# A change to a kernel

A Trainium2 kernel in Tile for eight cores. Each change is traced through the code before it is run; then its result is given, and at the end why.

## The inputs

From the reference program:

~~~python
kernel_name = 'mk_xattn_ffn_d1_seqx_r8_bac557'
~~~

The reference program's inputs, by name, type and shape, before any split over the cores:

~~~text
x: bfloat16 [16, 56, 512]
ctx_4096: bfloat16 [16, 1500, 512]
L0_xattn_Wq: bfloat16 [512, 512]
L0_xattn_bq: bfloat16 [512]
L0_xattn_Wk: bfloat16 [512, 512]
L0_xattn_bk: bfloat16 [512]
L0_ffn_gate_w: bfloat16 [16, 512]
L0_ffn_bias: bfloat16 [16]
L0_ffn_Wg: bfloat16 [16, 256, 512]
L0_ffn_Wu: bfloat16 [16, 256, 512]
L0_ffn_Wd: bfloat16 [16, 512, 256]
L0_ffn_Sg: bfloat16 [256, 512]
L0_ffn_Su: bfloat16 [256, 512]
L0_ffn_Sd: bfloat16 [512, 256]
~~~

## The kernel

This version passes the check below.

~~~python
from concourse import bass, mybir
BF = mybir.dt.bfloat16
F32 = mybir.dt.float32
ACTF = mybir.ActivationFunctionType
ALU = mybir.AluOpType
AX = mybir.AxisListType
ENG = mybir.EngineType
GROUP = [list(range(8))]
SHARD = ("core_a", "core_b", "hbm")
T = 56
NT = 12
FULL = 11
REST = 92
EPS = 1e-5
def input_shard_spec():
    return {
        "x": (SHARD, None, None),
        "ctx_4096": (SHARD, None, None),
        "L0_ffn_Wg": (SHARD, None, None),
        "L0_ffn_Wu": (SHARD, None, None),
        "L0_ffn_Wd": (SHARD, None, None),
    }
def kernel(tc, ins, outs):
    nc = tc.nc
    out = outs[0]
    x, ctx = ins["x"], ins["ctx_4096"]
    Wq, bq, Wk = ins["L0_xattn_Wq"], ins["L0_xattn_bq"], ins["L0_xattn_Wk"]
    gw, gb = ins["L0_ffn_gate_w"], ins["L0_ffn_bias"]
    Wg, Wu, Wd = ins["L0_ffn_Wg"], ins["L0_ffn_Wu"], ins["L0_ffn_Wd"]
    Sg, Su, Sd = ins["L0_ffn_Sg"], ins["L0_ffn_Su"], ins["L0_ffn_Sd"]
    with tc.sbuf_pool(name="sb", bufs=1) as sb, tc.sbuf_pool(name="wk", bufs=3) as wk, \
            tc.psum_pool(name="ptr", bufs=4) as ptr, tc.psum_pool(name="ps", bufs=2) as pS, \
            tc.psum_pool(name="pc", bufs=2) as pC:
        def st(shape, dt, name):
            return sb.tile(shape, dt, name=name)
        def bank(pool, name, dt=F32):
            return pool.tile([128, 512 if dt == F32 else 1024], dt, name=name, tag="t")
        xall = [st([128, 8, 4, T], BF, f"xall{b}") for b in range(2)]
        cwall = [st([128, 8, T], BF, f"cwall{b}") for b in range(2)]
        recv0 = st([128, 8, 4, T], BF, "recv0")
        recv1 = [st([128, 8, 2, T], BF, f"recv1{h}") for h in range(2)]
        gat0 = st([T, 8, 512], BF, "gat0")
        gat1 = [st([T, 8, 256], BF, f"gat1{h}") for h in range(2)]
        nc.scalar.preload_act_table_set("natural_log_exp_and_others")
        epst = st([128, 1], F32, "epst")
        onesb = st([128, 128], BF, "onesb")
        meanb = st([128, 128], BF, "meanb")
        ident = st([128, 128], BF, "ident")
        hot = st([128, 16, 128], BF, "hot")
        bqz = st([128, 512], BF, "bqz")
        diag = [st([128, T], BF, f"diag{b}") for b in range(2)]
        scx = [st([T, 20], F32, f"scx{b}") for b in range(2)]
        nc.vector.memset(onesb[:], 1.0)
        nc.vector.memset(bqz[:], 0.0)
        nc.vector.memset(epst[:], EPS)
        nc.gpsimd.affine_select(out=ident[:], in_=onesb[:], pattern=[[-1, 128]], compare_op=ALU.is_equal, fill=0.0, base=0, channel_multiplier=1)
        nc.vector.memset(meanb[:], 1.0 / 512)
        nc.gpsimd.memset(hot[:], 1.0)
        for b in range(2):
            nc.vector.memset(diag[b][:], 0.0)
            nc.vector.memset(cwall[b][:], 0.0)
            nc.vector.memset(scx[b][:], 1e30)
        nc.gpsimd.affine_select(out=hot[:], in_=hot[:], pattern=[[-1, 16], [0, 128]], compare_op=ALU.is_equal, fill=0.0, base=0, channel_multiplier=1)
        sel = st([128, 2, 128], BF, "sel")
        pid = nc.gpsimd.partition_id()
        nc.gpsimd.tensor_copy(sel[:], hot[:, bass.ds(pid * 2, 2), :])
        xs = st([112, 512], BF, "xs")
        nc.sync.dma_start(out=xs[:], in_=x[:, :, :].rearrange("b t d -> (b t) d"))
        wq = st([128, 4, 512], BF, "wq")
        nc.sync.dma_start(out=wq[:], in_=Wq[:, :].rearrange("(k p) d -> p k d", p=128))
        wkk = st([128, 4, 512], BF, "wkk")
        nc.sync.dma_start(out=wkk[:], in_=Wk[:, :].rearrange("(k p) d -> p k d", p=128))
        cx = []
        for b in range(2):
            c = st([128, NT, 512], BF, f"cx{b}")
            main = ctx[b, 0:FULL * 128, :].rearrange("(p i) d -> p i d", i=FULL)
            r0 = FULL * 128
            for lo, hi in ((0, 3), (3, 5), (5, 7), (7, 9), (9, 11)):
                nc.sync.dma_start(out=c[:, lo + 1:hi + 1, :], in_=main[:, lo:hi, :])
                if lo == 0:
                    nc.sync.dma_start(out=c[0:80, 0, :], in_=ctx[b, r0:r0 + 80, :])
                    nc.sync.dma_start(out=c[80:92, 0, :], in_=ctx[b, r0 + 80:r0 + 92, :])
            cx.append(c)
        nc.scalar.dma_start(out=bqz[0:1, :], in_=bq[:].rearrange("(o d) -> o d", o=1))
        gws = st([16, 512], BF, "gws")
        nc.scalar.dma_start(out=gws[:], in_=gw[:, :])
        gbb = st([T, 16], BF, "gbb")
        nc.scalar.dma_start(out=gbb[:], in_=gb[:].rearrange("(o e) -> o e", o=1).to_broadcast((T, 16)))
        wraw = {}
        for e in range(2):
            for nm, w in (("g", Wg), ("u", Wu)):
                t = st([128, 2, 512], BF, f"w{nm}{e}")
                nc.sync.dma_start(out=t[:], in_=w[e].rearrange("(i p) h -> p i h", p=128))
                wraw[nm, e] = t
        for e in range(2):
            t = st([128, 4, 256], BF, f"wd{e}")
            nc.sync.dma_start(out=t[:], in_=Wd[e].rearrange("(k p) i -> p k i", p=128))
            wraw["d", e] = t
        for nm, w in (("g", Sg), ("u", Su)):
            t = st([128, 2, 512], BF, f"s{nm}")
            nc.sync.dma_start(out=t[:], in_=w[:, :].rearrange("(i p) h -> p i h", p=128))
            wraw[nm, 2] = t
        t = st([128, 4, 256], BF, "sd")
        nc.sync.dma_start(out=t[:], in_=Sd[:, :].rearrange("(k p) i -> p k i", p=128))
        wraw["d", 2] = t
        flip = [0]
        def evac(dst, src, on=None):
            flip[0] ^= 1
            if on == "v" or on is None and flip[0]:
                nc.vector.tensor_copy(dst, src)
            else:
                nc.scalar.copy(dst, src)
        def transposes(dst, srcs, rows=128, on=None):
            ps = bank(ptr, "tr", BF)
            v = ps[:, 0:len(srcs) * rows].rearrange("p (n r) -> p n r", r=rows)
            for i, s in enumerate(srcs):
                nc.tensor.transpose(v[:, i, :], s, ident[0:rows, 0:rows])
            evac(dst, v, on)
        with tc.collective(replica_groups=GROUP, sems=10, shared_outs=[
                xall[0][:], xall[1][:], cwall[0][0:16], cwall[1][0:16], recv0[:], recv1[0][:], recv1[1][:], gat0[:], gat1[0][:], gat1[1][:]]) as cc, \
                tc.manual_schedule(engines={ENG.PE, ENG.Activation, ENG.DVE}):
            sems = list(cc.sems)
            bs = st([112, 6], F32, "bs1")
            mv = st([112, 2], F32, "mv1")
            nc.vector.bn_stats(bs[:], xs[:])
            nc.vector.bn_aggr(mv[:], bs[:])
            rs = st([112, 1], F32, "rs1")
            nc.scalar.activation(rs[:], mv[:, 1:2], ACTF.Ln, bias=epst[0:112])
            nc.scalar.activation(rs[:], rs[:], ACTF.Exp, scale=-0.5)
            xn = st([112, 512], BF, "xn1")
            nc.vector.tensor_scalar(xn[:], xs[:], mv[:, 0:1], rs[:], ALU.subtract, ALU.mult)
            scr = bank(pC, "scr")
            def warm(n):
                for _ in range(n):
                    nc.tensor.matmul(scr[:], onesb[:], onesb[:].unsqueeze(1).to_broadcast((128, 4, 128)), start=True, stop=True)
            warm(5)
            xT = st([128, 4, 112], BF, "xT")
            transposes(xT[:], [xs[:, k * 128:(k + 1) * 128] for k in range(4)], 112, "s")
            warm(3)
            xnT = st([128, 4, 112], BF, "xnT1")
            transposes(xnT[:], [xn[:, k * 128:(k + 1) * 128] for k in range(4)], 112, "v")
            wqT = st([128, 4, 512], BF, "wqT")
            for d in range(4):
                transposes(wqT[:, :, d * 128:(d + 1) * 128], [wq[:, d, k * 128:(k + 1) * 128] for k in range(4)], on="vs"[d % 2])
            cT = [st([128, NT, 4, 128], BF, f"cT{b}") for b in range(2)]
            rows = [REST] + [128] * FULL
            def ctx_tile(b, j, on):
                r = rows[j]
                ps = bank(ptr, "tr", BF)
                v = ps[:, 0:512].rearrange("p (k r) -> p k r", k=4)
                for k in range(4):
                    nc.tensor.transpose(v[:, k, 0:r], cx[b][0:r, j, k * 128:(k + 1) * 128], ident[0:r, 0:r])
                evac(cT[b][:, j, :, 0:r], v[:, :, 0:r], on)
            def project(dst, w, src, bias, scale):
                for h in range(2):
                    P = bank(pC, "pq")
                    for d in (2 * h, 2 * h + 1):
                        o = P[:, (d % 2) * 112:(d % 2 + 1) * 112]
                        for k in range(4):
                            nc.tensor.matmul(o, w[:, k, d * 128:(d + 1) * 128], src[:, k, :], start=(k == 0), stop=(k == 3 and not bias))
                        if bias:
                            nc.tensor.matmul(o, bqz[:, d * 128:(d + 1) * 128], onesb[:, 0:112], start=False, stop=True)
                    v = P[:, 0:224].rearrange("p (k t) -> p k t", k=2)
                    if h == 0:
                        nc.vector.tensor_scalar(dst[:, 0:2], v, scale, None, ALU.mult)
                    else:
                        nc.scalar.activation(dst[:, 2:4], v, ACTF.Copy, scale=scale)
            qT = st([128, 4, 112], BF, "qT")
            project(qT, wqT, xnT, True, 1.0)
            ctx_tile(0, 1, "v")
            ctx_tile(0, 2, "s")
            ctx_tile(0, 3, "v")
            q2 = st([128, 4, 112], BF, "q2")
            project(q2, wkk, qT, False, 512.0 ** -0.5)
            S = {}
            pm = [[st([128, T], BF, f"pm{b}{h}") for h in range(2)] for b in range(2)]
            def score(b, *js):
                for j in js:
                    h = j // 6
                    first = j in (1, 6)
                    if first:
                        S[b, h] = bank(pS, f"S{b}{h}")
                    o = (j % 6) * T
                    for k in range(4):
                        nc.tensor.matmul(S[b, h][0:rows[j], o:o + T], cT[b][:, j, k, 0:rows[j]], q2[:, k, b * T:(b + 1) * T],
                                         start=(first and k == 0), stop=False, skip_group_check=True)
            def tile_max(b, h, lo, hi, dst):
                nc.vector.tensor_reduce(dst[:], S[b, h][:, lo * T:hi * T].rearrange("p (i t) -> p t i", t=T), AX.X, ALU.max)
            def max_first(b):
                tile_max(b, 0, 1, 6, pm[b][0])
                nc.vector.tensor_tensor(pm[b][0][0:REST], pm[b][0][0:REST], S[b, 0][0:REST, 0:T], ALU.max)
            def max_second(b):
                tile_max(b, 1, 0, 4, pm[b][1])
                nc.vector.tensor_tensor(pm[b][0][:], pm[b][0][:], pm[b][1][:], ALU.max)
            def max_third(b):
                tile_max(b, 1, 4, 6, pm[b][1])
                nc.vector.tensor_tensor(pm[b][0][:], pm[b][0][:], pm[b][1][:], ALU.max)
            def row_max(b):
                pt = bank(pC, "pt", BF)
                nc.tensor.transpose(pt[0:T, 0:128], pm[b][0][:], ident[:])
                mx = st([T, 1], F32, f"mx{b}")
                nc.vector.tensor_reduce(mx[:], pt[0:T, 0:128], AX.X, ALU.max)
                nc.vector.tensor_scalar(diag[b][0:T, :], ident[0:T, 0:T], mx[:], -1.0, ALU.mult, ALU.mult)
            at = [st([128, NT, T], BF, f"at{b}") for b in range(2)]
            def exps(b):
                d = diag[b][:].unsqueeze(1)
                S0, S1 = S[b, 0], S[b, 1]
                nc.tensor.matmul(S0[:, T:6 * T], onesb[:], d.to_broadcast((128, 5, T)), start=False, stop=False, skip_group_check=True)
                nc.tensor.matmul(S0[0:REST, 0:T], onesb[:, 0:REST], diag[b][:], start=False, stop=True, skip_group_check=True)
                nc.tensor.matmul(S1[:, 0:6 * T], onesb[:], d.to_broadcast((128, 6, T)), start=False, stop=True, skip_group_check=True)
                nc.scalar.activation(at[b][:, 1:6, :], S0[:, T:6 * T].rearrange("p (i t) -> p i t", t=T), ACTF.Exp)
                nc.scalar.activation(at[b][0:REST, 0, :], S0[0:REST, 0:T], ACTF.Exp)
                return nc.scalar.activation(at[b][:, 6:12, :], S1[:, 0:6 * T].rearrange("p (i t) -> p i t", t=T), ACTF.Exp)
            A = {}
            def attend(b, js):
                if 1 in js:
                    A[b] = bank(pC, f"A{b}")
                for j in js:
                    r = rows[j]
                    for dk in range(5):
                        lhs = cx[b][0:r, j, dk * 128:(dk + 1) * 128] if dk < 4 else onesb[0:r, :]
                        nc.tensor.matmul(A[b][:, dk * T:(dk + 1) * T], lhs, at[b][0:r, j, :], start=(j == 1 and dk == 0), stop=(j == 11 and dk == 4), skip_group_check=True)
            x2T = [st([128, 4, T], F32, f"x2T{b}") for b in range(2)]
            xn2 = [st([128, 4, T], BF, f"xn2{b}") for b in range(2)]
            xlo = [st([128, 4, T], BF, f"xlo{b}") for b in range(2)]
            sq = [st([128, 2, 4, T], BF, f"sq{b}") for b in range(2)]
            def residual(b):
                rc = st([128, T], F32, f"rc{b}")
                nc.vector.reciprocal(rc[:], A[b][:, 4 * T:5 * T])
                tmp = st([128, 4, T], F32, f"tmp{b}")
                nc.vector.tensor_tensor(tmp[:], A[b][:, 0:4 * T].rearrange("p (k t) -> p k t", k=4), rc[:].unsqueeze(1).to_broadcast((128, 4, T)), ALU.mult)
                nc.vector.tensor_tensor(x2T[b][:], tmp[:], xT[:, :, b * T:(b + 1) * T], ALU.add)
                nc.scalar.activation(sq[b][:, 1], x2T[b][:], ACTF.Square)
                nc.vector.tensor_copy(sq[b][:, 0], x2T[b][:])
            st2 = {}
            def norm2_stats(b):
                pst = bank(pC, f"pst{b}")
                for j in range(2):
                    for k in range(4):
                        nc.tensor.matmul(pst[:, j * T:(j + 1) * T], meanb[:], sq[b][:, j, k, :], start=(j == 0 and k == 0), stop=(j == 1 and k == 3), skip_group_check=True)
                st2[b] = pst
            def norm2_out(b, between=None):
                pst = st2[b]
                m2 = st([128, 2, T], F32, f"m2{b}")
                nc.vector.tensor_copy(m2[:], pst[:, 0:2 * T].rearrange("p (j t) -> p j t", j=2))
                mn = m2[:, 0]
                vr = st([128, T], F32, f"vr{b}")
                nc.vector.tensor_tensor(vr[:], mn, mn, ALU.mult)
                nc.vector.tensor_tensor(vr[:], m2[:, 1], vr[:], ALU.subtract)
                nc.vector.tensor_scalar(vr[:], vr[:], 0.0, None, ALU.max)
                nc.scalar.activation(vr[:], vr[:], ACTF.Ln, bias=epst[:])
                nc.scalar.activation(vr[:], vr[:], ACTF.Exp, scale=-0.5)
                xc = st([128, 4, T], F32, f"xc{b}")
                nc.vector.tensor_tensor(xc[:], x2T[b][:], mn.unsqueeze(1).to_broadcast((128, 4, T)), ALU.subtract)
                if between:
                    between()
                rstd = vr[:].unsqueeze(1).to_broadcast((128, 4, T))
                nc.vector.tensor_tensor(xn2[b][:], xc[:], rstd, ALU.mult)
                n = cc.remote_dma_broadcast_einops(xall[b][:], xn2[b][:], remote_sem=sems[b], repeat="R p k t -> S p R k t")
                cc.wait_inc(sems[b], n, acquire=[xall[b][:]])
                nc.vector.tensor_tensor(xc[:], xc[:], rstd, ALU.mult)
                nc.vector.tensor_tensor(xlo[b][:], xc[:], xn2[b][:], ALU.subtract)
            gwT = st([128, 4, 16], BF, "gwT")
            lgs = {}
            def gate_mm(b):
                lg = lgs[b] = bank(pC, f"lg{b}")
                for h, src in enumerate((xn2[b], xlo[b])):
                    for k in range(4):
                        nc.tensor.matmul(lg[0:T, 0:16], src[:, k, :], gwT[:, k, :], start=(h == 0 and k == 0), stop=(h == 1 and k == 3))
            def gate(b):
                lg = lgs[b]
                th = st([T, 16], F32, f"th{b}")
                sc = scx[b]
                if b == 0:
                    nc.scalar.activation(th[:], lg[0:T, 0:16], ACTF.Exp, scale=-1.0)
                    nc.vector.tensor_scalar(th[:], th[:], 1.0, None, ALU.add)
                    nc.vector.reciprocal(th[:], th[:])
                else:
                    nc.scalar.activation(th[:], lg[0:T, 0:16], ACTF.Tanh, scale=0.5)
                    nc.vector.tensor_scalar(th[:], th[:], 0.5, 0.5, ALU.mult, ALU.add)
                nc.vector.tensor_tensor(sc[:, 0:16], th[:], gbb[:], ALU.add)
                m8 = st([T, 8], F32, f"m8{b}")
                nc.vector.max(m8[:], sc[:, 0:16])
                nc.vector.memset(m8[:, 4:8], 1e30)
                rep = st([T, 20], F32, f"rep{b}")
                nc.vector.match_replace(rep[:], m8[:], sc[:], 0.0)
                w = st([T, 16], F32, f"w{b}")
                ws = st([T, 1], F32, f"ws{b}")
                nc.vector.scalar_tensor_tensor(w[:], sc[:, 0:16], 1.0, rep[:, 0:16], ALU.mult, ALU.subtract, accum_out=ws[:])
                nc.vector.tensor_scalar(ws[:], ws[:], 1e-20, None, ALU.add)
                nc.vector.reciprocal(ws[:], ws[:])
                cw = st([T, 16], BF, f"cw{b}")
                nc.vector.tensor_scalar(cw[:], w[:], ws[:], None, ALU.mult)
                return cw
            def send_cw(b, cw):
                ps = bank(pC, "cwt", BF)
                nc.tensor.transpose(ps[0:16, 0:T], cw[:], ident[0:T, 0:T])
                cwT = st([16, T], BF, f"cwT{b}")
                nc.vector.tensor_copy(cwT[:], ps[0:16, 0:T])
                n = cc.remote_dma_broadcast_einops(cwall[b][0:16], cwT[:], remote_sem=sems[2 + b], repeat="R p t -> S p R t")
                cc.wait_inc(sems[2 + b], n, acquire=[cwall[b][0:16]])
            wT = {}
            todo = []
            for e in range(3):
                for nm in ("g", "u"):
                    wT[nm, e] = st([128, 4, 256], BF, f"w{nm}T{e}")
                wT["d", e] = st([128, 2, 512], BF, f"wdT{e}")
            def w_in(on, nm, e, i):
                transposes(wT[nm, e][:, :, i * 128:(i + 1) * 128], [wraw[nm, e][:, i, k * 128:(k + 1) * 128] for k in range(4)], on=on)
            def w_out(on, e, i):
                transposes(wT["d", e][:, i, :].rearrange("p (k r) -> p k r", k=4), [wraw["d", e][:, k, i * 128:(i + 1) * 128] for k in range(4)], on=on)
            for e in range(2):
                for nm in ("g", "u"):
                    for i in range(2):
                        todo.append((w_in, (nm, e, i)))
            for e in range(2):
                for i in range(2):
                    todo.append((w_out, (e, i)))
            for nm in ("g", "u"):
                for i in range(2):
                    todo.append((w_in, (nm, 2, i)))
            for i in range(2):
                todo.append((w_out, (2, i)))
            def fill(n, on):
                for c in range(n):
                    f, a = todo.pop(0)
                    f(on[c % len(on)], *a)
            cwB = {}
            def spread_cw(b):
                for e in range(2):
                    P = bank(pC, "cwp")
                    nc.tensor.matmul(P[:, 0:448], sel[:, e, :], cwall[b][:].rearrange("p r t -> p (r t)"), start=True, stop=True)
                    t = wk.tile([128, 448], BF, name="cwB", tag=f"cwB{e}")
                    nc.scalar.copy(t[:], P[:, 0:448])
                    cwB[b, e] = t
            z = [st([128, 4, 448], BF, f"z{b}") for b in range(2)]
            pend = {}
            def unit_mm(b, e, i):
                G, U = bank(ptr, "G"), bank(pS, "U")
                for P, nm in ((G, "g"), (U, "u")):
                    for k in range(4):
                        nc.tensor.matmul(P[:, 0:448], wT[nm, e][:, k, i * 128:(i + 1) * 128], xall[b][:, :, k, :], start=(k == 0), stop=(k == 3))
                s = wk.tile([128, 448], BF, name="s", tag="s")
                nc.scalar.activation(s[:], G[:, 0:448], ACTF.Silu)
                t = wk.tile([128, 448], BF, name="t", tag="tt", bufs=4)
                nc.vector.tensor_tensor(t[:], U[:, 0:448], s[:], ALU.mult)
                pend[b, e, i] = t
            def unit_cw(b, e, i):
                nc.vector.tensor_tensor(z[b][:, e * 2 + i, :], pend[b, e, i][:], cwB[b, e][:], ALU.mult)
            def down(b, k, dst):
                D = bank(ptr, "D")
                for j in range(4):
                    nc.tensor.matmul(D[:, 0:448], wT["d", j // 2][:, j % 2, k * 128:(k + 1) * 128], z[b][:, j, :], start=(j == 0), stop=(j == 3))
                evac(dst, D[:, 0:448].rearrange("p (r t) -> p r t", t=T))
            zs = [st([128, 2, T], BF, f"zs{b}") for b in range(2)]
            def shared(b):
                P = bank(pC, "sh")
                for j, nm in enumerate(("g", "u")):
                    for i in range(2):
                        o = (j * 2 + i) * T
                        for k in range(4):
                            nc.tensor.matmul(P[:, o:o + T], wT[nm, 2][:, k, i * 128:(i + 1) * 128], xn2[b][:, k, :], start=(j == 0 and i == 0 and k == 0), stop=(j == 1 and i == 1 and k == 3), skip_group_check=True)
                s = st([128, 2 * T], BF, f"shs{b}")
                nc.scalar.activation(s[:], P[:, 0:2 * T], ACTF.Silu)
                nc.vector.tensor_tensor(zs[b][:].rearrange("p i t -> p (i t)"), P[:, 2 * T:4 * T], s[:], ALU.mult)
            fo = [st([T, 512], BF, f"fo{b}") for b in range(2)]
            def finish(b, k0, n, src):
                O = bank(pC, "O")
                for k in range(n):
                    for i in range(2):
                        nc.tensor.matmul(O[:, k * T:(k + 1) * T], wT["d", 2][:, i, (k0 + k) * 128:(k0 + k + 1) * 128], zs[b][:, i, :], start=(k == 0 and i == 0), stop=False, skip_group_check=True)
                for r in range(8):
                    nc.tensor.matmul(O[:, 0:n * T], ident[:], src[:, r].rearrange("p k t -> p (k t)"), start=False, stop=(r == 7), skip_group_check=True)
                f = st([128, n, T], BF, f"f{b}{k0}")
                nc.vector.tensor_tensor(f[:], O[:, 0:n * T].rearrange("p (k t) -> p k t", t=T), x2T[b][:, k0:k0 + n, :], ALU.add)
                return f
            def token_major(b, k0, n, f):
                ps = bank(pC, "ot", BF)
                for k in range(n):
                    nc.tensor.transpose(ps[0:T, k * 128:(k + 1) * 128], f[:, k, :], ident[:])
                nc.vector.tensor_copy(fo[b][:, k0 * 128:(k0 + n) * 128], ps[0:T, 0:n * 128])
            def gather(b, lo, dst, s):
                n = dst.shape[2]
                inc = cc.remote_dma_broadcast_einops(dst[:], fo[b][:, lo:lo + n], remote_sem=s, repeat="R p d -> S p R d")
                cc.wait_inc(s, inc, acquire=[dst[:]])
                nc.sync.dma_start(out=out.rearrange("(r b) t d -> b t r d", b=2)[b][:, :, lo:lo + n], in_=dst[:])
            transposes(gwT[:], [gws[:, k * 128:(k + 1) * 128] for k in range(4)], 16, "s")
            ctx_tile(0, 0, "v")
            ctx_tile(0, 4, "s")
            ctx_tile(0, 5, "v")
            score(0, 1, 2, 3, 0)
            ctx_tile(0, 6, "s")
            ctx_tile(0, 7, "v")
            score(0, 4, 5)
            ctx_tile(0, 8, "v")
            ctx_tile(0, 9, "s")
            max_first(0)
            score(0, 6, 7)
            ctx_tile(0, 10, "v")
            ctx_tile(0, 11, "s")
            score(0, 8, 9)
            max_second(0)
            score(0, 10, 11)
            max_third(0)
            ctx_tile(1, 1, "s")
            ctx_tile(1, 2, "s")
            row_max(0)
            ctx_tile(1, 3, "s")
            exps(0)
            ctx_tile(1, 0, "v")
            ctx_tile(1, 4, "v")
            ctx_tile(1, 5, "v")
            attend(0, (1, 2, 3, 4, 5, 0))
            ctx_tile(1, 6, "v")
            ctx_tile(1, 7, "s")
            attend(0, range(6, 12))
            ctx_tile(1, 8, "v")
            ctx_tile(1, 9, "s")
            residual(0)
            score(1, 1, 2, 3, 0, 4, 5)
            ctx_tile(1, 10, "s")
            ctx_tile(1, 11, "s")
            score(1, 6, 7, 8, 9)
            norm2_stats(0)
            score(1, 10, 11)
            max_first(1)
            fill(2, "s")
            norm2_out(0, (lambda: (max_second(1), max_third(1))))
            row_max(1)
            fill(4, "vs")
            exps(1)
            gate_mm(0)
            fill(2, "v")
            attend(1, (1, 2, 3, 4, 5, 0))
            cw = gate(0)
            fill(2, "s")
            attend(1, range(6, 12))
            send_cw(0, cw)
            fill(2, "s")
            residual(1)
            fill(4, "s")
            norm2_stats(1)
            norm2_out(1)
            nc.scalar.preload_act_table_set("silu_and_others")
            fill(2, "s")
            unit_mm(0, 0, 0)
            spread_cw(0)
            gate_mm(1)
            cw = gate(1)
            unit_cw(0, 0, 0)
            unit_mm(0, 0, 1)
            send_cw(1, cw)
            unit_cw(0, 0, 1)
            unit_mm(0, 1, 0)
            unit_cw(0, 1, 0)
            unit_mm(0, 1, 1)
            unit_cw(0, 1, 1)
            shared(0)
            spread_cw(1)
            part0 = st([128, 4, 8, T], BF, "part0")
            for k in range(4):
                down(0, k, part0[:, k])
            n = cc.remote_dma_broadcast_einops(recv0[:], part0[:], remote_sem=sems[4], rearrange="R p k S t -> S p R k t")
            cc.wait_inc(sems[4], n, acquire=[recv0[:]])
            for e in range(2):
                for i in range(2):
                    unit_mm(1, e, i)
                    unit_cw(1, e, i)
                    if (e, i) == (1, 0):
                        f = finish(0, 0, 4, recv0)
            token_major(0, 0, 4, f)
            gather(0, 0, gat0, sems[7])
            part1 = [st([128, 2, 8, T], BF, f"part1{h}") for h in range(2)]
            for h in range(2):
                for k in range(2):
                    down(1, 2 * h + k, part1[h][:, k])
                n = cc.remote_dma_broadcast_einops(recv1[h][:], part1[h][:], remote_sem=sems[5 + h], rearrange="R p k S t -> S p R k t")
                cc.wait_inc(sems[5 + h], n, acquire=[recv1[h][:]])
            shared(1)
            for h in range(2):
                f = finish(1, 2 * h, 2, recv1[h])
                token_major(1, 2 * h, 2, f)
                gather(1, h * 256, gat1[h], sems[8 + h])
~~~

## The check

Each version is built for the chip and then run in the instruction-level simulator with its race detector on. The run must end, and the outputs must be finite and agree with the reference within bounds. A version can fail by a data race, a semaphore race, a deadlock, NaN or inf, wrong values, a read of memory that it has not written, or a refusal by the build. The simulator fills memory that was never written with NaN and refuses most reads of bytes that still belong to an earlier tile. Tile gives a tile its slot at its first write; tiles of one tag take their slots in the order in which the code first writes them, while other ready work may be reordered; a deadlock over slots is found when the kernel is built.

## Change 1, to the kernel above

~~~diff
--- before.py
+++ after.py
@@ -1,6 +1,7 @@
 from concourse import bass, mybir
 BF = mybir.dt.bfloat16
 F32 = mybir.dt.float32
+I32 = mybir.dt.int32
 ACTF = mybir.ActivationFunctionType
 ALU = mybir.AluOpType
 AX = mybir.AxisListType
@@ -45,16 +46,16 @@
         epst = st([128, 1], F32, "epst")
         onesb = st([128, 128], BF, "onesb")
         meanb = st([128, 128], BF, "meanb")
+        meanf = st([128, 128], F32, "meanf")
         ident = st([128, 128], BF, "ident")
         hot = st([128, 16, 128], BF, "hot")
-        bqz = st([128, 512], BF, "bqz")
         diag = [st([128, T], BF, f"diag{b}") for b in range(2)]
         scx = [st([T, 20], F32, f"scx{b}") for b in range(2)]
         nc.vector.memset(onesb[:], 1.0)
-        nc.vector.memset(bqz[:], 0.0)
         nc.vector.memset(epst[:], EPS)
         nc.gpsimd.affine_select(out=ident[:], in_=onesb[:], pattern=[[-1, 128]], compare_op=ALU.is_equal, fill=0.0, base=0, channel_multiplier=1)
         nc.vector.memset(meanb[:], 1.0 / 512)
+        nc.gpsimd.memset(meanf[:], 1.0 / 512)
         nc.gpsimd.memset(hot[:], 1.0)
         for b in range(2):
             nc.vector.memset(diag[b][:], 0.0)
@@ -81,7 +82,8 @@
                     nc.sync.dma_start(out=c[0:80, 0, :], in_=ctx[b, r0:r0 + 80, :])
                     nc.sync.dma_start(out=c[80:92, 0, :], in_=ctx[b, r0 + 80:r0 + 92, :])
             cx.append(c)
-        nc.scalar.dma_start(out=bqz[0:1, :], in_=bq[:].rearrange("(o d) -> o d", o=1))
+        bqT = st([128, 4], BF, "bqT")
+        nc.scalar.dma_start(out=bqT[:], in_=bq[:].rearrange("(k p) -> p k", p=128))
         gws = st([16, 512], BF, "gws")
         nc.scalar.dma_start(out=gws[:], in_=gw[:, :])
         gbb = st([T, 16], BF, "gbb")
@@ -134,9 +136,7 @@
                 for _ in range(n):
                     nc.tensor.matmul(scr[:], onesb[:], onesb[:].unsqueeze(1).to_broadcast((128, 4, 128)), start=True, stop=True)
             warm(5)
-            xT = st([128, 4, 112], BF, "xT")
-            transposes(xT[:], [xs[:, k * 128:(k + 1) * 128] for k in range(4)], 112, "s")
-            warm(3)
+            warm(4)
             xnT = st([128, 4, 112], BF, "xnT1")
             transposes(xnT[:], [xn[:, k * 128:(k + 1) * 128] for k in range(4)], 112, "v")
             wqT = st([128, 4, 512], BF, "wqT")
@@ -151,27 +151,28 @@
                 for k in range(4):
                     nc.tensor.transpose(v[:, k, 0:r], cx[b][0:r, j, k * 128:(k + 1) * 128], ident[0:r, 0:r])
                 evac(cT[b][:, j, :, 0:r], v[:, :, 0:r], on)
-            def project(dst, w, src, bias, scale):
+            def project(dst, w, src, scale=None):
                 for h in range(2):
                     P = bank(pC, "pq")
                     for d in (2 * h, 2 * h + 1):
                         o = P[:, (d % 2) * 112:(d % 2 + 1) * 112]
                         for k in range(4):
-                            nc.tensor.matmul(o, w[:, k, d * 128:(d + 1) * 128], src[:, k, :], start=(k == 0), stop=(k == 3 and not bias))
-                        if bias:
-                            nc.tensor.matmul(o, bqz[:, d * 128:(d + 1) * 128], onesb[:, 0:112], start=False, stop=True)
+                            nc.tensor.matmul(o, w[:, k, d * 128:(d + 1) * 128], src[:, k, :], start=(k == 0), stop=(k == 3))
                     v = P[:, 0:224].rearrange("p (k t) -> p k t", k=2)
-                    if h == 0:
-                        nc.vector.tensor_scalar(dst[:, 0:2], v, scale, None, ALU.mult)
+                    o = dst[:, 2 * h:2 * h + 2]
+                    if scale is None:
+                        nc.vector.tensor_tensor(o, v, bqT[:, 2 * h:2 * h + 2].unsqueeze(2).to_broadcast((128, 2, 112)), ALU.add)
+                    elif h == 0:
+                        nc.vector.tensor_scalar(o, v, scale, None, ALU.mult)
                     else:
-                        nc.scalar.activation(dst[:, 2:4], v, ACTF.Copy, scale=scale)
+                        nc.scalar.activation(o, v, ACTF.Copy, scale=scale)
             qT = st([128, 4, 112], BF, "qT")
-            project(qT, wqT, xnT, True, 1.0)
+            project(qT, wqT, xnT)
             ctx_tile(0, 1, "v")
             ctx_tile(0, 2, "s")
             ctx_tile(0, 3, "v")
             q2 = st([128, 4, 112], BF, "q2")
-            project(q2, wkk, qT, False, 512.0 ** -0.5)
+            project(q2, wkk, qT, 512.0 ** -0.5)
             S = {}
             pm = [[st([128, T], BF, f"pm{b}{h}") for h in range(2)] for b in range(2)]
             def score(b, *js):
@@ -212,54 +213,67 @@
                 nc.scalar.activation(at[b][0:REST, 0, :], S0[0:REST, 0:T], ACTF.Exp)
                 return nc.scalar.activation(at[b][:, 6:12, :], S1[:, 0:6 * T].rearrange("p (i t) -> p i t", t=T), ACTF.Exp)
             A = {}
-            def attend(b, js):
-                if 1 in js:
-                    A[b] = bank(pC, f"A{b}")
-                for j in js:
-                    r = rows[j]
-                    for dk in range(5):
-                        lhs = cx[b][0:r, j, dk * 128:(dk + 1) * 128] if dk < 4 else onesb[0:r, :]
-                        nc.tensor.matmul(A[b][:, dk * T:(dk + 1) * T], lhs, at[b][0:r, j, :], start=(j == 1 and dk == 0), stop=(j == 11 and dk == 4), skip_group_check=True)
+            order = (1, 2, 3, 4, 5, 0, 6, 7, 8, 9, 10, 11)
             x2T = [st([128, 4, T], F32, f"x2T{b}") for b in range(2)]
+            xc = [st([128, 4, T], F32, f"xc{b}") for b in range(2)]
             xn2 = [st([128, 4, T], BF, f"xn2{b}") for b in range(2)]
             xlo = [st([128, 4, T], BF, f"xlo{b}") for b in range(2)]
-            sq = [st([128, 2, 4, T], BF, f"sq{b}") for b in range(2)]
-            def residual(b):
-                rc = st([128, T], F32, f"rc{b}")
-                nc.vector.reciprocal(rc[:], A[b][:, 4 * T:5 * T])
-                tmp = st([128, 4, T], F32, f"tmp{b}")
-                nc.vector.tensor_tensor(tmp[:], A[b][:, 0:4 * T].rearrange("p (k t) -> p k t", k=4), rc[:].unsqueeze(1).to_broadcast((128, 4, T)), ALU.mult)
-                nc.vector.tensor_tensor(x2T[b][:], tmp[:], xT[:, :, b * T:(b + 1) * T], ALU.add)
-                nc.scalar.activation(sq[b][:, 1], x2T[b][:], ACTF.Square)
-                nc.vector.tensor_copy(sq[b][:, 0], x2T[b][:])
-            st2 = {}
-            def norm2_stats(b):
-                pst = bank(pC, f"pst{b}")
-                for j in range(2):
-                    for k in range(4):
-                        nc.tensor.matmul(pst[:, j * T:(j + 1) * T], meanb[:], sq[b][:, j, k, :], start=(j == 0 and k == 0), stop=(j == 1 and k == 3), skip_group_check=True)
-                st2[b] = pst
-            def norm2_out(b, between=None):
-                pst = st2[b]
-                m2 = st([128, 2, T], F32, f"m2{b}")
-                nc.vector.tensor_copy(m2[:], pst[:, 0:2 * T].rearrange("p (j t) -> p j t", j=2))
-                mn = m2[:, 0]
-                vr = st([128, T], F32, f"vr{b}")
-                nc.vector.tensor_tensor(vr[:], mn, mn, ALU.mult)
-                nc.vector.tensor_tensor(vr[:], m2[:, 1], vr[:], ALU.subtract)
-                nc.vector.tensor_scalar(vr[:], vr[:], 0.0, None, ALU.max)
-                nc.scalar.activation(vr[:], vr[:], ACTF.Ln, bias=epst[:])
-                nc.scalar.activation(vr[:], vr[:], ACTF.Exp, scale=-0.5)
-                xc = st([128, 4, T], F32, f"xc{b}")
-                nc.vector.tensor_tensor(xc[:], x2T[b][:], mn.unsqueeze(1).to_broadcast((128, 4, T)), ALU.subtract)
-                if between:
-                    between()
-                rstd = vr[:].unsqueeze(1).to_broadcast((128, 4, T))
-                nc.vector.tensor_tensor(xn2[b][:], xc[:], rstd, ALU.mult)
+            sq = [st([128, 4, T], BF, f"sq{b}") for b in range(2)]
+            rc = [st([128, T], F32, f"rc{b}") for b in range(2)]
+            rstd = {}
+            def row_sums(b):
+                A[b, 0], A[b, 1] = bank(pC, f"A0{b}"), bank(pC, f"A1{b}")
+                for j in order:
+                    nc.tensor.matmul(A[b, 1][:, 2 * T:3 * T], onesb[0:rows[j], :], at[b][0:rows[j], j, :], start=(j == 1), stop=(j == 11), skip_group_check=True)
+            def attend(b, h):
+                for dk in range(2):
+                    for j in order:
+                        c0 = (2 * h + dk) * 128
+                        nc.tensor.matmul(A[b, h][:, dk * T:(dk + 1) * T], cx[b][0:rows[j], j, c0:c0 + 128], at[b][0:rows[j], j, :],
+                                         start=(dk == 0 and j == 1), stop=(dk == 1 and j == 11), skip_group_check=True)
+            def recip(b):
+                nc.vector.reciprocal(rc[b][:], A[b, 1][:, 2 * T:3 * T])
+            def residual(b, h):
+                o = x2T[b][:, 2 * h:2 * h + 2]
+                nc.vector.tensor_tensor(o, A[b, h][:, 0:2 * T].rearrange("p (k t) -> p k t", k=2), rc[b][:].unsqueeze(1).to_broadcast((128, 2, T)), ALU.mult)
+                nc.vector.tensor_tensor(o, o, xT[:, 2 * h:2 * h + 2, b * T:(b + 1) * T], ALU.add)
+            def mean_mm(b):
+                M = A[b, "m"] = bank(pC, f"M{b}")
+                for k in range(4):
+                    nc.tensor.matmul(M[:, 0:T], meanf[:], x2T[b][:, k, :], start=(k == 0), stop=(k == 3))
+            def center(b):
+                for h in range(2):
+                    o = xc[b][:, 2 * h:2 * h + 2]
+                    nc.vector.tensor_tensor(o, x2T[b][:, 2 * h:2 * h + 2], A[b, "m"][:, 0:T].unsqueeze(1).to_broadcast((128, 2, T)), ALU.subtract)
+                    nc.scalar.activation(sq[b][:, 2 * h:2 * h + 2], o, ACTF.Square)
+            def var_mm(b):
+                V = A[b, "v"] = bank(pC, f"V{b}")
+                for k in range(4):
+                    nc.tensor.matmul(V[:, 0:T], meanb[:], sq[b][:, k, :], start=(k == 0), stop=(k == 3))
+            def rstd_act(b):
+                r = st([128, T], F32, f"r{b}")
+                nc.scalar.activation(r[:], A[b, "v"][:, 0:T], ACTF.Ln, bias=epst[:])
+                nc.scalar.activation(r[:], r[:], ACTF.Exp, scale=-0.5)
+                rstd[b] = r[:].unsqueeze(1).to_broadcast((128, 4, T))
+            def rstd_newton(b):
+                v = st([128, T], F32, f"v{b}")
+                nc.vector.tensor_scalar(v[:], A[b, "v"][:, 0:T], EPS, None, ALU.add)
+                y = st([128, T], I32, f"y{b}")
+                h = st([128, T], F32, f"h{b}")
+                nc.vector.tensor_scalar(y[:], v[:].bitcast(I32), -0.5, float(0x5F3759DF), ALU.mult, ALU.add)
+                yf = y[:].bitcast(F32)
+                rstd[b] = yf.unsqueeze(1).to_broadcast((128, 4, T))
+                def step():
+                    nc.vector.tensor_tensor(h[:], yf, yf, ALU.mult)
+                    nc.vector.scalar_tensor_tensor(h[:], h[:], -0.5, v[:], ALU.mult, ALU.mult)
+                    nc.vector.scalar_tensor_tensor(yf, h[:], 1.5, yf, ALU.add, ALU.mult)
+                return step
+            def normed(b):
+                nc.vector.tensor_tensor(xn2[b][:], xc[b][:], rstd[b], ALU.mult)
                 n = cc.remote_dma_broadcast_einops(xall[b][:], xn2[b][:], remote_sem=sems[b], repeat="R p k t -> S p R k t")
                 cc.wait_inc(sems[b], n, acquire=[xall[b][:]])
-                nc.vector.tensor_tensor(xc[:], xc[:], rstd, ALU.mult)
-                nc.vector.tensor_tensor(xlo[b][:], xc[:], xn2[b][:], ALU.subtract)
+                nc.gpsimd.tensor_tensor(xc[b][:], xc[b][:], rstd[b], ALU.mult)
+                nc.gpsimd.tensor_tensor(xlo[b][:], xc[b][:], xn2[b][:], ALU.subtract)
             gwT = st([128, 4, 16], BF, "gwT")
             lgs = {}
             def gate_mm(b):
@@ -271,13 +285,8 @@
                 lg = lgs[b]
                 th = st([T, 16], F32, f"th{b}")
                 sc = scx[b]
-                if b == 0:
-                    nc.scalar.activation(th[:], lg[0:T, 0:16], ACTF.Exp, scale=-1.0)
-                    nc.vector.tensor_scalar(th[:], th[:], 1.0, None, ALU.add)
-                    nc.vector.reciprocal(th[:], th[:])
-                else:
-                    nc.scalar.activation(th[:], lg[0:T, 0:16], ACTF.Tanh, scale=0.5)
-                    nc.vector.tensor_scalar(th[:], th[:], 0.5, 0.5, ALU.mult, ALU.add)
+                nc.scalar.activation(th[:], lg[0:T, 0:16], ACTF.Tanh, scale=0.5)
+                nc.vector.tensor_scalar(th[:], th[:], 0.5, 0.5, ALU.mult, ALU.add)
                 nc.vector.tensor_tensor(sc[:, 0:16], th[:], gbb[:], ALU.add)
                 m8 = st([T, 8], F32, f"m8{b}")
                 nc.vector.max(m8[:], sc[:, 0:16])
@@ -293,7 +302,7 @@
                 nc.vector.tensor_scalar(cw[:], w[:], ws[:], None, ALU.mult)
                 return cw
             def send_cw(b, cw):
-                ps = bank(pC, "cwt", BF)
+                ps = bank(pS, "cwt", BF)
                 nc.tensor.transpose(ps[0:16, 0:T], cw[:], ident[0:T, 0:T])
                 cwT = st([16, T], BF, f"cwT{b}")
                 nc.vector.tensor_copy(cwT[:], ps[0:16, 0:T])
@@ -328,27 +337,32 @@
             cwB = {}
             def spread_cw(b):
                 for e in range(2):
-                    P = bank(pC, "cwp")
+                    P = bank(pS, "cwp")
                     nc.tensor.matmul(P[:, 0:448], sel[:, e, :], cwall[b][:].rearrange("p r t -> p (r t)"), start=True, stop=True)
                     t = wk.tile([128, 448], BF, name="cwB", tag=f"cwB{e}")
-                    nc.scalar.copy(t[:], P[:, 0:448])
+                    nc.scalar.activation(t[:], P[:, 0:448], ACTF.Copy, scale=0.5)
                     cwB[b, e] = t
             z = [st([128, 4, 448], BF, f"z{b}") for b in range(2)]
             pend = {}
             def unit_mm(b, e, i):
-                G, U = bank(ptr, "G"), bank(pS, "U")
+                G, U = bank(ptr, "G"), bank(ptr, "U")
                 for P, nm in ((G, "g"), (U, "u")):
                     for k in range(4):
                         nc.tensor.matmul(P[:, 0:448], wT[nm, e][:, k, i * 128:(i + 1) * 128], xall[b][:, :, k, :], start=(k == 0), stop=(k == 3))
-                s = wk.tile([128, 448], BF, name="s", tag="s")
-                nc.scalar.activation(s[:], G[:, 0:448], ACTF.Silu)
+                s = wk.tile([128, 448], F32, name="s", tag="s")
+                nc.scalar.activation(s[:], G[:, 0:448], ACTF.Tanh, scale=0.5)
+                pend[b, e, i] = (G, U, s)
+            def unit_gu(b, e, i):
+                G, U, s = pend[b, e, i]
                 t = wk.tile([128, 448], BF, name="t", tag="tt", bufs=4)
-                nc.vector.tensor_tensor(t[:], U[:, 0:448], s[:], ALU.mult)
+                a = wk.tile([128, 448], BF, name="a", tag="ta", bufs=2)
+                nc.vector.scalar_tensor_tensor(a[:], s[:], 1.0, G[:, 0:448], ALU.add, ALU.mult)
+                nc.vector.tensor_tensor(t[:], U[:, 0:448], a[:], ALU.mult)
                 pend[b, e, i] = t
             def unit_cw(b, e, i):
                 nc.vector.tensor_tensor(z[b][:, e * 2 + i, :], pend[b, e, i][:], cwB[b, e][:], ALU.mult)
             def down(b, k, dst):
-                D = bank(ptr, "D")
+                D = bank(pS, "D")
                 for j in range(4):
                     nc.tensor.matmul(D[:, 0:448], wT["d", j // 2][:, j % 2, k * 128:(k + 1) * 128], z[b][:, j, :], start=(j == 0), stop=(j == 3))
                 evac(dst, D[:, 0:448].rearrange("p (r t) -> p r t", t=T))
@@ -360,9 +374,11 @@
                         o = (j * 2 + i) * T
                         for k in range(4):
                             nc.tensor.matmul(P[:, o:o + T], wT[nm, 2][:, k, i * 128:(i + 1) * 128], xn2[b][:, k, :], start=(j == 0 and i == 0 and k == 0), stop=(j == 1 and i == 1 and k == 3), skip_group_check=True)
-                s = st([128, 2 * T], BF, f"shs{b}")
-                nc.scalar.activation(s[:], P[:, 0:2 * T], ACTF.Silu)
-                nc.vector.tensor_tensor(zs[b][:].rearrange("p i t -> p (i t)"), P[:, 2 * T:4 * T], s[:], ALU.mult)
+                s = st([128, 2 * T], F32, f"shs{b}")
+                a = st([128, 2 * T], F32, f"sha{b}")
+                nc.scalar.activation(s[:], P[:, 0:2 * T], ACTF.Tanh, scale=0.5)
+                nc.vector.scalar_tensor_tensor(a[:], s[:], 1.0, P[:, 0:2 * T], ALU.add, ALU.mult)
+                nc.vector.scalar_tensor_tensor(zs[b][:].rearrange("p i t -> p (i t)"), P[:, 2 * T:4 * T], 0.5, a[:], ALU.mult, ALU.mult)
             fo = [st([T, 512], BF, f"fo{b}") for b in range(2)]
             def finish(b, k0, n, src):
                 O = bank(pC, "O")
@@ -384,7 +400,6 @@
                 inc = cc.remote_dma_broadcast_einops(dst[:], fo[b][:, lo:lo + n], remote_sem=s, repeat="R p d -> S p R d")
                 cc.wait_inc(s, inc, acquire=[dst[:]])
                 nc.sync.dma_start(out=out.rearrange("(r b) t d -> b t r d", b=2)[b][:, :, lo:lo + n], in_=dst[:])
-            transposes(gwT[:], [gws[:, k * 128:(k + 1) * 128] for k in range(4)], 16, "s")
             ctx_tile(0, 0, "v")
             ctx_tile(0, 4, "s")
             ctx_tile(0, 5, "v")
@@ -402,69 +417,97 @@
             max_second(0)
             score(0, 10, 11)
             max_third(0)
+            xT = st([128, 4, 112], BF, "xT")
+            transposes(xT[:], [xs[:, k * 128:(k + 1) * 128] for k in range(4)], 112, "s")
             ctx_tile(1, 1, "s")
+            row_max(0)
             ctx_tile(1, 2, "s")
-            row_max(0)
-            ctx_tile(1, 3, "s")
+            transposes(gwT[:], [gws[:, k * 128:(k + 1) * 128] for k in range(4)], 16, "s")
             exps(0)
+            ctx_tile(1, 3, "v")
             ctx_tile(1, 0, "v")
-            ctx_tile(1, 4, "v")
-            ctx_tile(1, 5, "v")
-            attend(0, (1, 2, 3, 4, 5, 0))
-            ctx_tile(1, 6, "v")
-            ctx_tile(1, 7, "s")
-            attend(0, range(6, 12))
+            row_sums(0)
+            attend(0, 0)
+            recip(0)
+            attend(0, 1)
+            residual(0, 0)
+            ctx_tile(1, 4, "s")
+            ctx_tile(1, 5, "s")
+            residual(0, 1)
+            score(1, 1, 2, 3, 0)
+            mean_mm(0)
+            center(0)
+            ctx_tile(1, 6, "s")
+            score(1, 4, 5)
+            var_mm(0)
+            rstd_act(0)
+            nc.scalar.preload_act_table_set("exp_and_others")
+            max_first(1)
+            ctx_tile(1, 7, "v")
+            normed(0)
             ctx_tile(1, 8, "v")
-            ctx_tile(1, 9, "s")
-            residual(0)
-            score(1, 1, 2, 3, 0, 4, 5)
-            ctx_tile(1, 10, "s")
+            ctx_tile(1, 9, "v")
+            score(1, 6, 7)
+            ctx_tile(1, 10, "v")
             ctx_tile(1, 11, "s")
-            score(1, 6, 7, 8, 9)
-            norm2_stats(0)
+            score(1, 8, 9)
+            fill(2, "sv")
+            max_second(1)
+            gate_mm(0)
             score(1, 10, 11)
-            max_first(1)
+            max_third(1)
+            fill(2, "sv")
+            row_max(1)
+            unit_mm(0, 0, 0)
+            exps(1)
+            cw = gate(0)
+            unit_gu(0, 0, 0)
+            fill(2, "v")
+            row_sums(1)
+            recip(1)
+            attend(1, 0)
+            send_cw(0, cw)
+            attend(1, 1)
+            residual(1, 0)
+            residual(1, 1)
+            unit_mm(0, 0, 1)
+            unit_gu(0, 0, 1)
+            mean_mm(1)
+            center(1)
+            spread_cw(0)
+            unit_cw(0, 0, 0)
             fill(2, "s")
-            norm2_out(0, (lambda: (max_second(1), max_third(1))))
-            row_max(1)
-            fill(4, "vs")
-            exps(1)
-            gate_mm(0)
-            fill(2, "v")
-            attend(1, (1, 2, 3, 4, 5, 0))
-            cw = gate(0)
-            fill(2, "s")
-            attend(1, range(6, 12))
-            send_cw(0, cw)
-            fill(2, "s")
-            residual(1)
+            var_mm(1)
+            step = rstd_newton(1)
+            step()
+            unit_mm(0, 1, 0)
+            step()
+            unit_cw(0, 0, 1)
+            step()
+            normed(1)
+            unit_gu(0, 1, 0)
             fill(4, "s")
-            norm2_stats(1)
-            norm2_out(1)
-            nc.scalar.preload_act_table_set("silu_and_others")
-            fill(2, "s")
-            unit_mm(0, 0, 0)
-            spread_cw(0)
+            unit_mm(0, 1, 1)
+            unit_cw(0, 1, 0)
+            unit_gu(0, 1, 1)
             gate_mm(1)
             cw = gate(1)
-            unit_cw(0, 0, 0)
-            unit_mm(0, 0, 1)
-            send_cw(1, cw)
-            unit_cw(0, 0, 1)
-            unit_mm(0, 1, 0)
-            unit_cw(0, 1, 0)
-            unit_mm(0, 1, 1)
             unit_cw(0, 1, 1)
-            shared(0)
-            spread_cw(1)
             part0 = st([128, 4, 8, T], BF, "part0")
+            fill(6, "s")
             for k in range(4):
                 down(0, k, part0[:, k])
+                if k == 1:
+                    send_cw(1, cw)
             n = cc.remote_dma_broadcast_einops(recv0[:], part0[:], remote_sem=sems[4], rearrange="R p k S t -> S p R k t")
             cc.wait_inc(sems[4], n, acquire=[recv0[:]])
+            shared(0)
             for e in range(2):
                 for i in range(2):
                     unit_mm(1, e, i)
+                    unit_gu(1, e, i)
+                    if (e, i) == (0, 0):
+                        spread_cw(1)
                     unit_cw(1, e, i)
                     if (e, i) == (1, 0):
                         f = finish(0, 0, 4, recv0)
~~~

### Trace

1. Hunks in order.
   - `I32`, `meanf` (F32, 512 B per partition) are added and `bqz` removed.
   - `bqT` [128,4] is loaded by a DMA from `bq` viewed as `(k p) -> p k`.
   - The `xT` transposes move later. `warm(3)` becomes `warm(4)`.
   - `project` adds the bias on DVE.
   - `attend`, `residual` and the norm are split into `row_sums`, `attend(b,h)`, `recip`, `residual(b,h)`, `mean_mm`, `center`, `var_mm`, `rstd_act` or `rstd_newton`, and `normed`, with two GpSimd ops.
   - `gate` always uses Tanh.
   - `cwt`, `cwp` and `D` move to `pS`; `U` moves to `ptr`.
   - Silu becomes Tanh arithmetic with `unit_gu`, `a` (tag `ta`, bufs 2) and F32 `s`; `cwB` is scaled by 0.5.
   - The main sequence is reordered.

2. Bias: does `bqT` put the right value on each lane? Output block d has partition p equal to feature d*128+p, and `bqT[p,d]` = bq[d*128+p]. Half h adds columns 2h:2h+2 over 112 tokens. The operands are `v` in PSUM and `bqT` in SBUF, so one PSUM input. The stop flag now sits at k==3. The DMA has 2-byte runs, 512 in all, about 32 per engine at k=16, far below the Trainium skill's 65,535 HWDGE descriptor limit. The skill calls such access slow, one descriptor per element, not illegal. Whether the builder demands an extra permission is not printed. The values agree.

3. PSUM flags in `A[b,1]`. `row_sums` writes columns 112:168 with start at j=1 and stop at j=11. Then `attend(b,1)` issues start at dk=0, j=1 in the same bank. Does that destroy the sums? The Trainium skill's PSUM page states that a first matmul clears bits, not data, over the bank. The sums are already complete, and `attend` touches only 0:112. For dk=1 the first matmul has no start, finds clear bits in 56:112, and overwrites. The j=0 trip contracts 92 rows of `cx`, `at` and `onesb`, all written. `recip` is written before `attend(b,1)` for both batches, and Tile orders same-bank accesses, so DVE's read precedes PE's second group. No collision follows.

4. Slots in `pC` (2). First writes run scr, four pq, pt0, A1(0), A0(0), M0, V0, lg0, pt1, A1(1), A0(1), M1, V1, lg1, sh, O and ot.
   - A1(0) and A0(0) need pt0 and the last pq gone; both have earlier readers.
   - M0 and V0 follow both residuals, in slots those residuals free.
   - lg0 takes M0's slot after `center(0)`; pt1 takes V0's after `rstd_act(0)`.
   - lg0 lives until `gate(0)`. Then A1(1) takes pt1's slot after `row_max(1)`, and A0(1) takes lg0's.
   - The Tanh of `gate(0)` follows `exps(1)` on ACT, whose PE matmuls precede `row_sums(1)`. No wait points backwards.
   - M1 and V1 follow the residuals; lg1 follows `center(1)`.
   The `tile()` calls list A0 before A1, but slots go by first write. The chain closes.

5. Slots in `pS` (2): S00, S01, S10, S11, cwt0, two cwp, D, D, cwt1, D, D. S10 comes after `exps(0)`. cwt0 is written on PE after `row_sums(1)`, which needs `exps(1)` finished with S10. `cwp` evacuates on ACT. In `down`, cwt1 follows k=1 and needs only the evacuation of D0. No blocking.

6. Slots in `ptr` (4). `unit_mm(0,0,0)` holds G and U until `unit_gu(0,0,0)`; nothing in between takes `ptr`, and `fill(2,"v")` comes after the gu. `unit_mm(0,1,0)` holds two until `unit_gu(0,1,0)`, with only DVE steps, `unit_cw` and `normed` between. In the last loop each unit_mm is followed by its gu. Can DVE block on an ACT instruction that waits for DVE? `unit_gu(0,0,0)` waits for a Tanh issued before `exps(1)`; `exps(1)` needs only `row_max(1)`, earlier on DVE. It closes.

7. `fill` sums to 2+2+2+2+4+6 = 18, the length of `todo`. The first 4 give g0 and u0 before `unit_mm(0,0,0)`. The next 2 give g1; 2 more give u1 before `unit_mm(0,1,0)`. The 4 give both wd tiles before `down`. The 6 give the shared weights before `shared(0)`. Nothing is read unwritten.

8. Scores for batch 1: tiles 1,2,3,0 are transposed before `score(1,1,2,3,0)`; 4,5 before theirs; 6,7, then 8,9, then 10,11 likewise. `max_first(1)` follows score 4,5; `max_second(1)` follows 8,9; `max_third(1)` follows 10,11. `xT` and `gwT` are written before `residual(0,0)` and `gate_mm(0)`.

9. Arithmetic. silu(G) = 0.5·G·(1+tanh(G/2)); `a` is twice that and `cwB` carries 0.5. `shared` multiplies by 0.5. Correct in both. The DVE ops in `unit_gu` and `shared` have one PSUM input and one SBUF input.

10. Newton: is the seed valid when the engine computes in fp32? Bits of 1.0 are 1065353216; times -0.5 plus 1597463007 gives about 1064786399, off by tens after rounding, harmless against a 3 percent seed. Three steps bring it near fp32. `h` = -0.5·v·y², then (h+1.5)·y. EPS is included in `v`. The `pend` entry is a tuple only until `unit_gu`, and each `unit_cw` follows its gu.

11. Norm. `mean_mm` multiplies F32 `meanf` by F32 `x2T`; the language text lets matmul load fp32 weights itself. `sq` holds squares of centred values, `meanb` is exactly 1/512. GpSimd in `normed` touches only `xc`, `rstd`, `xn2`, `xlo`, all SBUF. Does its in-place write of `xc` race with DVE's read for `xn2`? Tile tracks that write-after-read, and `gate_mm` waits on `xlo`.

12. Remote traffic: the `sems` indices keep one producer each: 0, 2, 1, 3, 4, then 7, 5, 6, 8, 9. `spread_cw(0)` and `spread_cw(1)` follow their sends; a peer's send never needs this core's spread of that batch. `send_cw(1)` falls before the `part0` send. No cycle across cores.

13. Tables: `exp_and_others` carries exp and tanh by the Trainium skill, with copy as filler. Square in `center(1)` is a cheap function, and the back end inserts a load where needed.

14. Weighing: the riskiest new access is the second start in bank `A[b,1]` after the row sums, closed by the clear touching bits only and `recip` preceding it. Remaining doubt is the builder's view of the strided `bqT` load and the int32 seed. The forecast is a pass.

Verdict before the run: it passes the check (chance of passing: 79 in 100).

### Result

The version passed the check.

## Why change 1 passed

A near version deadlocked:

~~~text
concourse.bass_interp.DeadlockException: Deadlock detected!
Tile cwt_824 (needed by I-825, InstMatmult from kernel.py::306) is waiting for a slot of tag 't' of pool 'pc' (bufs=2); all of that tag's slots are held by A01_785, A11_786.
If the tiles on a line above must be live at the same time, raise bufs= for their tag or give some of them another tag.
Core 0, ins I-827, InstTensorCopy from kernel.py::308 deadlocked waiting for instruction I-825, InstMatmult from kernel.py::306 to complete in instruction I-827
[cut]
~~~

From that version to this one:

~~~diff
--- before.py
+++ after.py
@@ -303,5 +303,5 @@
                 return cw
             def send_cw(b, cw):
-                ps = bank(pC, "cwt", BF)
+                ps = bank(pS, "cwt", BF)
                 nc.tensor.transpose(ps[0:16, 0:T], cw[:], ident[0:T, 0:T])
                 cwT = st([16, T], BF, f"cwT{b}")
@@ -338,5 +338,5 @@
             def spread_cw(b):
                 for e in range(2):
-                    P = bank(pC, "cwp")
+                    P = bank(pS, "cwp")
                     nc.tensor.matmul(P[:, 0:448], sel[:, e, :], cwall[b][:].rearrange("p r t -> p (r t)"), start=True, stop=True)
                     t = wk.tile([128, 448], BF, name="cwB", tag=f"cwB{e}")
~~~

The change could most easily have broken at the slot for `cwt`. Batch 1's attention now uses two `pC` banks, `A[b, 0]` and `A[b, 1]`, and `send_cw(0, cw)` sits between `attend(1, 0)` and `attend(1, 1)`. Pool `pc` has two slots, so both are held at that point.

The near version wrote `ps = bank(pC, "cwt", BF)`, and its message names the pair: `cwt_824` waits for a slot held by `A01_785` and `A11_786`. The copy into `cwT` (I-827) waits for the transpose (I-825). The rest follows from the code. PE and DVE are under `tc.manual_schedule`; `residual(1, 0)`, which would end `A01`, stands behind that copy on DVE, and `A11` still needs `attend(1, 1)`, behind the transpose on PE. The cycle closes.

`bank(pS, "cwt", BF)` removes it. The earlier holders in that pool are batch 1's score banks, last read in `exps(1)`, and `row_sums(1)` already needs their results. The kernel before the change kept `cwt` in `pC`, but its batch 1 attention held one bank.

The rule, from the message and the code: a tile cannot take a slot whose release stands behind its own first write. The `cwp` line changed too; the printed message does not reach it, and no run of that edit alone is shown.

On a chip. No chip run of this version is shown, and a pass in the simulator leaves that open.

The trace in hindsight. The forecast was right. Step 5 decided it: it put `cwt0` in `pS` after `row_sums(1)`, which needs `exps(1)`. It did not show that `pC` would have cycled, and step 14 named the second start in `A[b,1]` as the riskiest place instead.

Step 5's list ending "cwt1, D, D" gives 12 tiles; the code writes 18, adding two `cwp` and four `D` for batch 1. Step 4's list ending "sh, O and ot" leaves out five later tiles. Step 6, "needs only `row_max(1)`": `exps(1)` also needs the score banks, and on PE it follows `unit_mm(0, 0, 0)`, which reads `xall[0]`.

The pass settles step 14's open doubts, the `bqT` load and the int32 seed, for this check.

To carry over. When an accumulator is split over more banks of a two-slot pool and another tile is first written between its parts, check on each manually ordered engine that a holder's last reader comes before that tile's write and copy; otherwise move that write and copy behind the reader, give the tile a pool whose holders are already finished, or, if the banks allow, raise `bufs=` or give it another tag.
